# A change to a kernel

A Trainium2 kernel in raw Bass. Each change is traced through the code before it is run; then its result is given, and at the end why.

## The inputs

From the reference program:

~~~python
kernel_name = 'mk_gnn_preln_d4_gnn_r8_4be431'
~~~

The reference program's inputs, by name, type and shape:

~~~text
x: float32 [6250, 128]
src: int32 [106250]
dst: int32 [106250]
edge_attr_128: float32 [106250, 128]
L0_gnn_W1: float32 [128, 128]
L0_gnn_b1: float32 [128]
L0_gnn_W2: float32 [128, 128]
L0_gnn_b2: float32 [128]
L0_gnn_eps: float32 []
L1_gnn_W1: float32 [128, 128]
L1_gnn_b1: float32 [128]
L1_gnn_W2: float32 [128, 128]
L1_gnn_b2: float32 [128]
L1_gnn_gamma: float32 [128]
L1_gnn_beta: float32 [128]
L2_gnn_weight_l: float32 [128, 128]
L2_gnn_weight_r: float32 [128, 128]
L2_gnn_att: float32 [1, 4, 32]
L2_gnn_bias: float32 [128]
L3_gnn_W_gcn: float32 [128, 128]
L3_gnn_b_gcn: float32 [128]
L3_gnn_W_ln: float32 [128, 128]
~~~

## The kernel

This version passes the check below. Parts that the changes do not touch are left out, as marked.

~~~python
from contextlib import ExitStack
import concourse.bass as bass
from concourse import mybir
f32 = mybir.dt.float32
i32 = mybir.dt.int32
ALU = mybir.AluOpType
ACT = mybir.ActivationFunctionType
AX = mybir.AxisListType
P = 128
BIG = 1e30
LN_EPS = 1e-5
BN_EPS = 1e-5
# ... lines 13 to 16 left out
RING = 4
CB = 4
class Chain:
    def __init__(self, eng, sem):
        self.eng, self.sem, self.base, self.n = eng, sem, 0, 0
# ... lines 22 to 30 left out
    def one(self, ins):
        self.base += 1
        self.n = self.base
        ins.then_inc(self.sem, 1)
        self.eng.wait_ge(self.sem, self.n)
def build(nc, x, src, dst, edge_attr, g0_w1, g0_b1, g0_w2, g0_b2, g0_eps, g1_w1, g1_b1, g1_w2, g1_b2,
          g1_gamma, g1_beta, g2_wl, g2_wr, g2_att, g2_bias, g3_w, g3_b, g3_wln, out):
    N = x.shape[0]
    E = src.shape[0]
    ITERS = -(-E // (P * GT * RING))
    GROUPS = ITERS * RING
    T = GROUPS * GT
    NB = -(-N // P)
    CHUNKS = -(-(NB + 1) // CB)
    NBP = CHUNKS * CB
    NW = NBP * P
    CHAINS = 32
    SEG = T // CHAINS
    SL = SEG * P
    assert SEG * CHAINS == T and HEADS * CHAINS == P and N + P <= NW and CHUNKS % 2 == 1
    FULL = E // P
# ... lines 52 to 54 left out
    with ctx:
        def sb(name, shape, dt=f32):
            return ctx.enter_context(nc.sbuf_tensor(name, shape, dt))
        def sem(name):
            return ctx.enter_context(nc.semaphore(name))
        def dram(name, shape, dt=f32):
            return nc.dram_tensor(name, shape, dt, kind="Internal").ap()
        table = [dram(f"table{n}", [NW, P]) for n in range(4)]
        hl_table = dram("hl_table", [NW, P])
# ... lines 64 to 69 left out
        H = sb("H", [P, NBP, P])
        HT = sb("HT", [P, NW + 4])
        AD = sb("AD", [P, 2, NW + 4])
        ACC, DEG = AD[:, 0, :], AD[:, 1, :]
# ... lines 74 to 79 left out
        EA = sb("EA", [P, RING * GT, P])
        G = sb("G", [P, RING * GT, P])
        MSG = sb("MSG", [P, 2 * GT, P])
        OH = sb("OH", [P, RING * GT, P])
        OHT = OH[:, 2 * GT:4 * GT, :]
        EL = sb("EL", [P, T, HEADS])
        IDX = sb("IDX", [P, RING * GT], i32)
        ident = sb("ident", [P, P])
        iota_row = sb("iota_row", [P, P])
        ones = sb("ones", [P, P])
        W = {n: sb("w_" + n, [P, P]) for n in ("g0_1", "g0_2", "g1_1", "g1_2", "g3", "ln_raw", "ln")}
        WLR = sb("w_lr", [P, 2 * P])
# ... lines 92 to 98 left out
        consts = sb("consts", [P, 2])
# ... lines 100 to 104 left out
        LABEL = sb("LABEL", [P, NBP], i32)
        PS = ctx.enter_context(nc.psum_tensor("PS", [P, 8, GT * P], f32))
        S, F = HT[:, 0:SL], HT[:, SL:2 * SL]
        NEW = ACC[:, 0:SL + 1]
# ... lines 109 to 120 left out
        x_stage, pair, ea_stage = OH[:, 1, :], small[:, 0:2], EA[:, RING * GT - 1, :]
# ... lines 122 to 137 left out
        s_deg0 = sem("degrees_cleared")
# ... lines 139 to 142 left out
        s_dsd = sem("degree_roots_ready")
        s_ln = sem("norm_scales_ready")
        s_h = sem("h_ready")
        s_tab = sem("table_written")
        s_tp = sem("h_transposed")
        s_acc0 = sem("accumulator_started")
        s_ht = sem("ht_ready")
# ... lines 150 to 152 left out
        s_xj = [sem(f"xj_stored_{q}") for q in range(RING)]
# ... lines 154 to 158 left out
        s_mm = sem("group_products_done")
# ... lines 160 to 172 left out
        s_lk = sem("leaky_ready")
        s_lg = sem("logit_product_done")
# ... lines 175 to 180 stand in the diff
        s_scc = sem("scan_input_copied")
        s_seg = sem("scan_lines_loaded")
        s_cr = sem("chain_ends_ready")
# ... lines 184 to 192 left out
        s_out = sem("output_written")
# ... lines 194 to 205 left out
        s_sxw = sem("sort_rows_scattered")
# ... lines 207 to 210 left out
        s_sea = sem("sort_edge_rows_loaded")
        s_spw = sem("sort_pairs_scattered")
# ... lines 213 to 217 left out
        s_sdone = sem("sorted_tables_ready")
        s_us = sem("unsort_rows_stored")
# ... lines 220 to 229 stand in the diff
            here = GWIN[0:1, bass.ds(i * RING, RING)] if grouped else WIN[0:1, bass.ds(i * (RING * GT), RING * GT)]
            return nc.values_load_multi_w_load_instructions(
                here, engines=[which], min_val=0, max_val=N,
                skip_runtime_bounds_check_because="a window starts at a destination, or at N in the padding")[1]
        def chunks(eng, body):
            with eng.Fori(0, CHUNKS // 2) as j:
                body(2 * j, 0)
                body(2 * j + 1, 1)
            body(CHUNKS - 1, 0)
# ... lines 239 to 247 left out
        def either(eng, body):
            with eng.If(eng.value_load(flag[0:1, 1:2], min_val=0, max_val=1) != 0):
                body(False)
            with eng.Else():
                body(True)
# ... lines 253 to 258 stand in the diff
        @block.sync
        def _(sp):
            def edges(view, ap, n):
                full = FULL // P
                last = FULL - full * P
                sp.dma_start(view[:, 0:full, :], ap[0:full * P * P].rearrange("(g p f) -> p g f", p=P, f=P)).then_inc(s_raw, 16)
                sp.dma_start(view[0:last, full, :], ap[full * P * P:FULL * P].rearrange("(p f) -> p f", f=P)).then_inc(s_raw, 16)
                sp.dma_start(view[last:last + 1, full, 0:n - FULL * P], ap[FULL * P:n].unsqueeze(0)).then_inc(s_raw, 16)
# ... lines 267 to 270 left out
            sp.dma_start(X[:, 0:NB - 1, :], x[0:(NB - 1) * P, :].rearrange("(b p) f -> p b f", p=P)).then_inc(s_x, 16)
            sp.dma_start(X[0:REST, NB - 1, :], x[(NB - 1) * P:N, :]).then_inc(s_x, 16)
            for name, ap in (("g0_1", g0_w1), ("g0_2", g0_w2), ("g1_1", g1_w1), ("g1_2", g1_w2), ("g3", g3_w), ("ln_raw", g3_wln)):
                sp.dma_start(W[name][:], ap).then_inc(s_w, 16)
            sp.dma_start(WLR[:, 0:P], g2_wl).then_inc(s_w, 16)
            sp.dma_start(WLR[:, P:2 * P], g2_wr).then_inc(s_w, 16)
# ... lines 277 to 282 left out
            def by_tile(view, ap):
                whole = T // P
                return ((view[:, 0:whole], ap[0:whole * P * P].rearrange("(g p f) -> p g f", p=P, f=P)),
                        (view[0:T - whole * P, whole], ap[whole * P * P:T * P].rearrange("(p f) -> p f", f=P)))
# ... lines 287 to 293 stand in the diff
                sp.dma_start(ea_stage[0:E - FULL * P, :], edge_attr[FULL * P:E, :]).then_inc(s_sea, 16)
                sp.wait_ge(s_scl, 1)
                sp.wait_ge(s_spw, T * 16)
                sp.wait_ge(s_sew, (FULL + 1) * 16)
                sp.wait_ge(s_sxw, NBP * 16)
                sp.dma_start(X[:], sorted_x.rearrange("(b p) f -> p b f", p=P)).then_inc(s_sld, 16)
                whole = T // P
                sp.dma_start(sorted_in[:, 0:whole].rearrange("p g f two -> p g (f two)"),
                             sorted_pairs[0:whole * P * P, :].rearrange("(g p f) two -> p g (f two)", p=P, f=P)).then_inc(s_sld, 16)
                sp.dma_start(sorted_in[0:T - whole * P, whole].rearrange("p f two -> p (f two)"),
                             sorted_pairs[whole * P * P:T * P, :].rearrange("(p f) two -> p (f two)", f=P)).then_inc(s_sld, 16)
# ... lines 305 to 308 left out
            sp.dma_start(dst_line[T * P + 1:T * P + 2].unsqueeze(0), ends[:, 1:2]).then_inc(s_line, 16)
            def store_table(n, count):
                view = table[n].rearrange("(b p) f -> p b f", p=P)
                def one(c, _):
                    sp.wait_ge(s_h, c + (CHUNKS * count + 1))
                    sp.dma_start(view[:, bass.ds(c * CB, CB), :], nodes(H, c)).then_inc(s_tab, 16)
                chunks(sp, one)
            store_table(0, 0)
            def load_layer0(rows_of_edges):
                ea_view = rows_of_edges[0:FULL * P, :].rearrange("(t p) f -> p t f", p=P)
                def load_ea(i, q, tiles=GT):
                    sp.wait_ge(s_msg, i * RING + (q + 1))
                    sp.dma_start(EA[:, q * GT:q * GT + tiles, :], ea_view[:, bass.ds(i * (RING * GT) + q * GT, tiles), :]).then_inc(s_ea[q], 16)
# ... lines 322 to 328 left out
                sp.dma_start(EA[0:E - FULL * P, tail_slot, :], rows_of_edges[FULL * P:E, :]).then_inc(s_ea[tail_slot // GT], 16)
            with sp.If(disordered(sp) != 0):
                load_layer0(sorted_ea)
            with sp.Else():
                load_layer0(edge_attr)
            store_table(1, 1)
            sp.wait_ge(s_line, 16 * 4)
            sp.wait_ge(s_m2, 2 * CHUNKS)
            for off, where in ((1, NEW), (0, KEEP)):
# ... lines 338 to 352 stand in the diff
            def keep_xj(i, q):
                sp.wait_ge(s_gath[q], i * (16 * GT) + 16 * GT * (GA * ITERS + 1))
                sp.dma_start(xj_store[bass.ds(i * RING + q, 1), :, :].rearrange("a p f -> p (a f)"),
                             G[:, q * GT:(q + 1) * GT, :].rearrange("p k f -> p (k f)")).then_inc(s_xj[q], 16)
            def attention_loads(grouped):
# ... lines 358 to 366 left out
                for q in range(RING):
                    keep_xj(ITERS - 1, q)
            either(sp, attention_loads)
            sp.wait_ge(s_zz, GROUPS)
            def load_xj(i, q):
                sp.wait_ge(s_msg, i * RING + (GROUPS + q + 1))
# ... lines 373 to 387 stand in the diff
                def put_back(b, n):
                    sp.wait_ge(s_ug, b * 16 + 16)
                    sp.dma_start(out[bass.ds(b * P, n), :], G[0:n, 0, :]).then_inc(s_out, 16)
# ... lines 391 to 397 stand in the diff
                with sp.Fori(0, whole) as c:
                    sp.wait_ge(s_x1, c + 1)
                    sp.dma_start(out_view[:, bass.ds(c * CB, CB), :], nodes(X, c)).then_inc(s_out, 16)
                sp.wait_ge(s_x1, CHUNKS)
# ... lines 402 to 408 stand in the diff
            nc.gpsimd.memset(src_raw, 0)
# ... lines 410 to 412 left out
            nc.gpsimd.memset(X[:, NB - 1:NBP, :], 0.0).then_inc(s_pre, 1)
# ... lines 414 to 418 left out
            nc.gpsimd.memset(ident[:], 0.0).then_inc(s_pre, 1)
            pool.wait_ge(s_pre, 2)
            nc.gpsimd.affine_select(out=ident[:], in_=ident[:], compare_op=ALU.not_equal, fill=1.0, base=0,
                                    pattern=[[-1, P]], channel_multiplier=1).then_inc(s_pre, 1)
# ... lines 423 to 428 stand in the diff
                with pool.Fori(0, NBP) as b:
                    pool.wait_ge(s_sxs, b + 1)
                    settle(pool)
                    nc.gpsimd.indirect_dma_start(sorted_x, bass.IndirectOffsetOnAxis(IDX[:, 0:1], 0), x_stage, None).then_inc(s_sxw, 16)
                def place_pairs(t):
                    pool.wait_ge(s_sst, t + 1)
                    settle(pool)
                    nc.gpsimd.indirect_dma_start(sorted_pairs, bass.IndirectOffsetOnAxis(IDX[:, 0:1], 0), pair, None).then_inc(s_spw, 16)
                def place_rows(t):
                    pool.wait_ge(s_sea, t * 16 + 16)
                    settle(pool)
                    nc.gpsimd.indirect_dma_start(sorted_ea, bass.IndirectOffsetOnAxis(IDX[:, 0:1], 0), ea_stage, None).then_inc(s_sew, 16)
# ... lines 441 to 447 left out
                pool.wait_ge(s_spw, T * 16)
            def gather(n, before, ready):
                for s, value in ready:
                    pool.wait_ge(s, value)
                with pool.Fori(0, ITERS) as i:
                    for q in range(RING):
                        before(i, q)
                        pool.wait_ge(s_idx, i * RING + (n * GROUPS + q + 1))
                        settle(pool)
                        for k in range(GT):
                            slot = q * GT + k
                            nc.gpsimd.indirect_dma_start(
                                G[:, slot, :], None, table[n],
                                bass.IndirectOffsetOnAxis(IDX[:, slot:slot + 1], 0)).then_inc(s_gath[q], 16)
# ... lines 462 to 474 stand in the diff
                    pool.wait_ge(s_mm, mm(i * RING + (q - RING + AB * GROUPS)))
                    pool.wait_ge(s_ea[q], i * 16 + (ea_before(q) + 16))
                    weight = EL[:, bass.ds(i * (RING * GT) + q * GT, GT), :].rearrange("p k h -> p (k h)").unsqueeze(2).to_broadcast([P, GT * HEADS, HF])
# ... lines 478 to 489 stand in the diff
        @block.scalar
        def _(act):
            chain = Chain(act, s_achain)
            act.sem_inc(s_el, CREDIT)
# ... lines 494 to 502 stand in the diff
                        indices(n, i + 1, q)
                with act.Fori(peel, ITERS - 1) as i:
                    for q in range(RING):
                        body(i, q)
                        indices(n, i + 1, q)
                for q in range(RING):
                    body(ITERS - 1, q)
            def norm_rows(n, before=lambda c, par: None):
# ... lines 511 to 513 left out
                def deviations(u, size):
                    act.wait_ge(s_var, u + (n * UNITS + 1))
                    nc.scalar.activation(blocks(SD, u, size), MVS[:, bass.ds(u * (2 * CB), size * CB), 1], ACT.Sqrt,
                                         bias=consts[:, 0:1]).then_inc(s_sd, 1)
                def rows_of(u, size):
                    act.wait_ge(s_ln, u + (n * UNITS + 1))
                    for k in range(size * CB):
# ... lines 521 to 525 left out
                        if k % CB == CB - 1:
                            last.then_inc(s_h, 1)
# ... lines 528 to 542 left out
            def copy_transposed(n, to, what):
# ... lines 544 to 550 stand in the diff
                                     ACT.Relu, bias=cols[:, bias:bias + 1]).then_inc(s_z, 1)
# ... lines 552 to 554 left out
            def rectify(i, q):
# ... lines 556 to 564 stand in the diff
                nc.scalar.activation(wide(ACC, c), PS[:, 6 + par, :], ACT.Identity, bias=cols[:, B02:B02 + 1]).then_inc(s_y, 1)
            hidden_chunk(1, B11, 0, 0)
            with act.Fori(0, CHUNKS // 2) as j:
# ... lines 568 to 572 left out
            nc.scalar.activation(small[:, 4:5], small[:, 4:5], ACT.Sqrt).then_inc(s_bsd, 1)
            act.wait_ge(s_bns, 1)
# ... lines 575 to 596 stand in the diff
                nc.scalar.copy(OHT[:, b * GT:(b + 1) * GT, :].rearrange("p k f -> p (k f)"), PS[:, b, :]).then_inc(s_oht, 1)
            def copy_logits(i, q):
                b = q % 2
                act.wait_ge(s_lg, i * RING + (q + 1))
                nc.scalar.copy(EL[:, bass.ds(i * (RING * GT) + q * GT, GT), :],
                               PS[:, 4 + b, 0:GT * HEADS].rearrange("p (k h) -> p k h", h=HEADS)).then_inc(s_el, 1)
            def attend(i, q):
                if q < RING - 1:
                    copy_oht(i, q + 1)
                elif not isinstance(i, int) or i < ITERS - 1:
                    copy_oht(i + 1, 0)
# ... lines 608 to 613 stand in the diff
                    copy_logits(i - 1, RING - 1)
            copy_oht(0, 0)
            turns(GA, attend, 1)
            copy_logits(ITERS - 1, RING - 1)
            for n, g in enumerate(range(0, SEG, GT)):
                w = min(GT, SEG - g)
                act.wait_ge(s_sc, n + 1)
                nc.scalar.copy(S[:, g * P:(g + w) * P], PS[:, n % 2, 0:w * P]).then_inc(s_scc, 1)
# ... lines 622 to 641 stand in the diff
                nc.scalar.activation(MSG[:, par * GT:(par + 1) * GT, :], MSG[:, par * GT:(par + 1) * GT, :],
                                     ACT.Relu, bias=cols[:, B3:B3 + 1]).then_inc(s_z, 1)
            chunks(act, hidden3)
        @block.vector
        def _(dve):
# ... lines 647 to 652 stand in the diff
                nc.vector.tensor_copy(SRC[:], PS[:, 0:2, :].rearrange("p b f -> p (b f)")[:, 0:T])
                nc.vector.tensor_copy(LD[:], PS[:, 2:4, :].rearrange("p b f -> p (b f)")[:, 0:T])
                return nc.vector.tensor_copy(WIN[:], PS[0:1, 4:6, :].rearrange("p b f -> p (b f)")[:, 0:T])
# ... lines 656 to 680 left out
            with dve.If(disordered(dve) != 0):
# ... lines 682 to 715 left out
                step.one(nc.vector.tensor_copy(NEWID[:, N:NW], NODE[:, N:NW]))
                step.one(nc.vector.tensor_tensor(H[:], NEWID.rearrange("p (b f) -> p b f", f=P),
# ... lines 718 to 729 stand in the diff
                        cols_c = slice(c * CB * P, (c + 1) * CB * P)
                        dve.wait_ge(s_sp, t * CHUNKS + (c + 1))
                        nc.vector.tensor_tensor(PROD[:, cols_c], PLACE[:, cols_c], PS[:, 2 * (c % 2), :], ALU.add)
                        nc.vector.tensor_tensor(PLACE[:, cols_c], PLACE[:, cols_c], PS[:, 2 * (c % 2) + 1, :], ALU.add).then_inc(s_sq, 1)
# ... lines 734 to 745 stand in the diff
                step.one(nc.vector.memset(X[:], 0.0))
# ... lines 747 to 755 left out
            def group_windows(grouped):
                if grouped:
                    dve.wait_ge(s_awp, 1)
                    nc.vector.tensor_tensor(LD[:], LD[:], PS[:, 4:6, :].rearrange("p b f -> p (b f)")[:, 0:T], ALU.add).then_inc(s_awd, 1)
                    dve.wait_ge(s_awd, 1)
                else:
                    dve.sem_inc(s_awd, 1)
# ... lines 763 to 772 left out
            def norm(n, layer=None):
                bank = 4 if layer == 1 else 6
# ... lines 775 to 837 left out
            def turns(produce, consume, lead=1, windows=True):
                def all_turns(grouped):
                    starts = lambda i: window_starts(mybir.EngineType.DVE, i, grouped) if windows else None
                    for q in range(lead):
                        produce(0, q)
                    with dve.Fori(0, ITERS - 1) as i:
                        here = starts(i)
                        for q in range(RING):
                            produce(*((i, q + lead) if q + lead < RING else (i + 1, q + lead - RING)))
                            consume(i, q, here, grouped)
                    here = starts(ITERS - 1)
                    for q in range(RING):
                        if q + lead < RING:
                            produce(ITERS - 1, q + lead)
                        consume(ITERS - 1, q, here, grouped)
                if windows:
                    either(dve, all_turns)
                else:
                    all_turns(False)
# ... lines 857 to 896 left out
            chain.one(nc.vector.tensor_tensor(NEW, new_i, keep_i, ALU.not_equal))
# ... lines 898 to 905 stand in the diff
            def leaky(i, q, *_):
                b = q % 2
# ... lines 908 to 918 stand in the diff
            nc.vector.tensor_copy(F.rearrange("p (g h j) -> p g h j", g=SEG, h=HEADS), el_view).then_inc(s_sort, 1)
            dve.wait_ge(s_scc, -(-SEG // GT))
            resolved = [0]
            local = H[:, 0:SEG, :].rearrange("p b f -> p (b f)")
            def scan(gate, data, join, outward, backward, initial):
# ... lines 924 to 932 left out
                for h in range(HEADS):
                    data_h = carry_rows[0:1, h * CHAINS:(h + 1) * CHAINS]
                    gate_h = carry_rows[0:1, P + h * CHAINS:P + (h + 1) * CHAINS]
                    to = carry[0:1, h, 0:CHAINS] if backward else carry[0:1, h, 1:CHAINS + 1]
# ... lines 937 to 945 left out
            ahead, behind = NEW[:, 1:SL + 1], NEW[:, 0:SL]
# ... lines 947 to 973 left out
            dve.wait_ge(s_ht, 2 * CHUNKS)
            turns(produce3, lambda i, q, starts, grouped: add(i, q, A3, starts, grouped), 2)
            dve.wait_ge(s_add, added(4 * GROUPS - 1))
            def times_dinv(c, par):
                nc.vector.tensor_tensor(MSG[:, par * GT:(par + 1) * GT, :].rearrange("p k f -> p (k f)"),
                                        wide(ACC, c), wide(DEG, c), ALU.mult).then_inc(s_dv, 1)
# ... lines 980 to 987 left out
            with dve.Fori(0, CHUNKS // 2) as j:
                for par in range(2):
                    times_dinv(2 * j + (par + 1), 1 - par)
                    last_rows(2 * j + par, par)
# ... lines 992 to 998 stand in the diff
        def _(pe):
            pe.sem_inc(s_mm, CREDIT)
            pe.wait_ge(s_pre, 3)
            pe.wait_ge(s_f, 1)
            def transpose_edges():
                for g in range(TG):
                    bank, off = divmod(g * P, GT * P)
# ... lines 1006 to 1011 left out
            nc.tensor.transpose(PS[0:1, 7, 0:P], small[:, 6:7], ident[:]).then_inc(s_badt, 1)
            pe.wait_ge(s_flag, 1)
            with pe.If(disordered(pe) != 0):
                for g in range(TG):
                    bank, off = divmod(g * P, GT * P)
# ... lines 1017 to 1042 left out
            nc.tensor.transpose(PS[:, 6, 0:P], W["ln_raw"][:], ident[:]).then_inc(s_tp0, 1)
            pe.wait_ge(s_ix, 2)
# ... lines 1045 to 1059 stand in the diff
                        for q in range(RING):
                            b = q % 2
                            pe.wait_ge(s_add, added(i * RING + (q - 2 + a * GROUPS)))
                            ready(i, q)
                            buf, at = rows_of(q)
                            for k in range(GT):
                                to = slice(0, P) if grouped else slice(k * P, (k + 1) * P)
                                first, final = not grouped or k == 0, not grouped or k == GT - 1
                                last = nc.tensor.matmul(PS[:, 2 * b, to], buf[:, at + k, :], OH[:, q * GT + k, :], start=first, stop=final)
                                if degrees:
                                    last = nc.tensor.matmul(PS[:, 2 * b + 1, to], ones[:], OH[:, q * GT + k, :], start=first, stop=final)
                            last.then_inc(s_mm, 1)
# ... lines 1072 to 1078 stand in the diff
                pe.wait_ge(s_relu, i * RING + (q + 1))
            aggregate(A0, ready0)
            def perceptron_in(n, w):
                def one(c):
                    if c >= 2:
                        pe.wait_ge(s_z, n * CHUNKS + c - 1)
                    nc.tensor.matmul(PS[:, 4 + c % 2, :], W[w][:], ACC[:, c * CB * P:(c + 1) * CB * P], start=True, stop=True).then_inc(s_m1, 1)
                return one
            pe.wait_ge(s_add, added(GROUPS - 1))
            first = perceptron_in(0, "g0_1")
            first(0)
            for c in range(CHUNKS):
# ... lines 1091 to 1093 left out
                if c >= 2:
                    pe.wait_ge(s_rows, c - 1)
# ... lines 1096 to 1102 stand in the diff
                pe.wait_ge(s_gath[q], i * (16 * GT) + 16 * GT * (G1 * ITERS + 1))
            aggregate(A1, ready1, True, lambda q: (G, q * GT))
            pe.wait_ge(s_add, added(2 * GROUPS - 1))
# ... lines 1106 to 1115 left out
            for c in range(CHUNKS):
                pe.wait_ge(s_bn, c + 1)
                if c >= 2:
                    pe.wait_ge(s_rows, CHUNKS + c - 1)
                for k in range(CB):
# ... lines 1121 to 1136 stand in the diff
                if not (isinstance(i, int) and i * RING + q < 2):
                    pe.wait_ge(s_oht, i * RING + (q + 1 - 2))
                for k in range(GT):
                    last = nc.tensor.transpose(PS[:, b, k * P:(k + 1) * P], OH[:, b * GT + k, :], ident[:])
                last.then_inc(s_ohtp, 1)
            def sums(i, q, grouped):
# ... lines 1143 to 1146 left out
                pe.wait_ge(s_gath[q], i * (16 * GT) + 16 * GT * (GA * ITERS + 1))
# ... lines 1148 to 1152 left out
                for k in range(GT):
                    to = PS[:, 2 + b, k * P:(k + 1) * P]
# ... lines 1155 to 1193 left out
            for n in range(4):
# ... lines 1195 to 1198 left out
                nc.tensor.transpose(PS[:, 7, 0:1], carry_rows[:, 0:P], ident[0:1, 0:1]).then_inc(s_cit, 1)
# ... lines 1200 to 1207 left out
            def ready_b(i, q):
                ohs(3, i, q)
                pe.wait_ge(s_msg, i * RING + (GROUPS + CREDIT + q + 1))
            aggregate(AB, ready_b, False, lambda q: (G, q * GT))
            pe.wait_ge(s_add, added(3 * GROUPS - 1))
            for c in range(CHUNKS):
                if c >= 2:
                    pe.wait_ge(s_rows, 2 * CHUNKS + c - 1)
                for k in range(CB):
# ... lines 1217 to 1231 stand in the diff
            aggregate(A3, ready3, False, lambda q: (G, q * GT))
            for c in range(CHUNKS):
# ... lines 1234 to 1258 left out
~~~

## The check

Each version is built for the chip and then run in the instruction-level simulator with its race detector on. The run must end, and the outputs must be finite and agree with the reference within bounds. A version can fail by a data race, a semaphore race, a deadlock, NaN or inf, wrong values, a read of memory that it has not written, or a refusal by the build. The simulator fills memory that was never written with NaN and refuses most reads of bytes that still belong to an earlier tile.

## Change 1, to the kernel above

~~~diff
--- before.py
+++ after.py
@@ -175,6 +175,7 @@
         s_el = sem("logits_copied")
         s_lrp = sem("table_product_done")
         s_lrc = sem("table_rows_staged")
+        s_st3 = sem("layer3_start_product")
         s_lrt = [sem(f"staged_rows_written_{par}") for par in range(2)]
         s_sort = sem("logits_by_chain")
         s_sc = sem("scan_input_transposed")
@@ -220,10 +221,11 @@
         s_ui = sem("unsort_indices_ready")
         s_ug = sem("unsort_rows_gathered")
         CREDIT = 4
+        DMA_CREDIT = 16
         mm = lambda g: g + (CREDIT + 1)
         added = lambda g: g * GT + (GT * (CREDIT + 1))
-        lr_stored = lambda par: 32 * (CHUNKS // 2 + 1 - par)
-        g3_stored = lambda par: 48 * (CHUNKS // 2 + 1 - par)
+        HR, HL, G3T = range(3)
+        stored = lambda k, par: 16 * (k + 1) * (CHUNKS // 2 + 1 - par)
         def settle(eng):
             eng.sem_inc(s_settle, 1)
         def window_starts(which, i, grouped):
@@ -253,6 +255,10 @@
         tail_slot = FULL - (ITERS - 1) * RING * GT
         def ea_before(q):
             return 16 * ITERS + (16 if q == tail_slot // GT else 0)
+        ROOTS = -(-NW // ITERS)
+        assert ROOTS * (ITERS - 1) < NW
+        def roots_of(i):
+            return NW - ROOTS * (ITERS - 1) if isinstance(i, int) and i == ITERS - 1 else ROOTS
         A0, A1, AB, A3 = range(4)
         G0, G1, GA, G3 = range(4)
         block = ctx.enter_context(nc.Block())
@@ -287,7 +293,8 @@
             sp.wait_ge(s_flag, 1)
             with sp.If(disordered(sp) != 0):
                 sp.wait_ge(s_sxs, 1)
-                with sp.Fori(0, FULL) as t:
+                sp.dma_start(ea_stage, edge_attr[0:P, :]).then_inc(s_sea, 16)
+                with sp.Fori(1, FULL) as t:
                     sp.wait_ge(s_sew, t * 16)
                     sp.dma_start(ea_stage, edge_attr[bass.ds(t * P, P), :]).then_inc(s_sea, 16)
                 sp.wait_ge(s_sew, FULL * 16)
@@ -338,15 +345,16 @@
                 line = bass.AP(dst_line.tensor, off, [[SL, CHAINS], [1, SL + 1]])
                 for h in range(HEADS):
                     sp.dma_start(where[h * CHAINS:(h + 1) * CHAINS, :].bitcast(i32), line).then_inc(s_seg, 16)
-            hl_view = hl_table.rearrange("(b p) f -> p b f", p=P)
-            hr_view = table[2].rearrange("(b p) f -> p b f", p=P)
-            def store_lr(c, par):
-                sp.wait_ge(s_lrc, c + 1)
-                sp.dma_start(hl_view[:, bass.ds(c * CB, CB), :], EA[:, par * CB:(par + 1) * CB, :]).then_inc(s_lrt[par], 16)
-                sp.dma_start(hr_view[:, bass.ds(c * CB, CB), :], G[:, par * CB:(par + 1) * CB, :]).then_inc(s_lrt[par], 16)
-            chunks(sp, store_lr)
+            def store_staged(k, to, staging):
+                view = to.rearrange("(b p) f -> p b f", p=P)
+                def one(c, par):
+                    sp.wait_ge(s_lrc, c + (k * CHUNKS + 1))
+                    sp.dma_start(view[:, bass.ds(c * CB, CB), :], staging[:, par * CB:(par + 1) * CB, :]).then_inc(s_lrt[par], 16)
+                chunks(sp, one)
+            store_staged(HR, table[2], G)
+            store_staged(HL, hl_table, EA)
             for par in range(2):
-                sp.wait_ge(s_lrt[par], lr_stored(par))
+                sp.wait_ge(s_lrt[par], stored(HL, par))
             def load_windows(starts, q, grouped):
                 for k in range(1 if grouped else GT):
                     sp.dma_start(EA[:, q * GT + k, :], hl_table[bass.ds(starts[q if grouped else q * GT + k], P), :]).then_inc(s_win[q], 16)
@@ -373,15 +381,11 @@
                 sp.dma_start(EA[:, q * GT:(q + 1) * GT, :].rearrange("p k f -> p (k f)"),
                              xj_store[bass.ds(i * RING + q, 1), :, :].rearrange("a p f -> p (a f)")).then_inc(s_ea[q], 16)
             for q in range(RING):
-                sp.wait_ge(s_xj[q], 16 * ITERS)
+                sp.wait_ge(s_xj[q], 16 * ITERS + DMA_CREDIT)
             with sp.Fori(0, ITERS) as i:
                 for q in range(RING):
                     load_xj(i, q)
-            g3_view = table[3].rearrange("(b p) f -> p b f", p=P)
-            def store_g3(c, par):
-                sp.wait_ge(s_lrc, c + (CHUNKS + 1))
-                sp.dma_start(g3_view[:, bass.ds(c * CB, CB), :], G[:, par * CB:(par + 1) * CB, :]).then_inc(s_lrt[par], 16)
-            chunks(sp, store_g3)
+            store_staged(G3T, table[3], G)
             with sp.If(disordered(sp) != 0):
                 sp.wait_ge(s_x1, CHUNKS)
                 sp.dma_start(sorted_x.rearrange("(b p) f -> p b f", p=P), X[:]).then_inc(s_us, 16)
@@ -391,7 +395,7 @@
                 with sp.Fori(0, NB - 1) as b:
                     put_back(b, P)
                 put_back(NB - 1, REST)
-                sp.wait_ge(s_out, NB * 16)
+                sp.wait_ge(s_out, NB * 16 + DMA_CREDIT)
             with sp.Else():
                 whole = (NB - 1) // CB
                 out_view = out[0:(NB - 1) * P, :].rearrange("(b p) f -> p b f", p=P)
@@ -402,7 +406,7 @@
                 if whole * CB < NB - 1:
                     sp.dma_start(out_view[:, whole * CB:NB - 1, :], X[:, whole * CB:NB - 1, :]).then_inc(s_out, 16)
                 sp.dma_start(out[(NB - 1) * P:N, :], X[0:REST, NB - 1, :]).then_inc(s_out, 16)
-                sp.wait_ge(s_out, 16 * (whole + (whole * CB < NB - 1) + 1))
+                sp.wait_ge(s_out, 16 * (whole + (whole * CB < NB - 1) + 1) + DMA_CREDIT)
         @block.gpsimd
         def _(pool):
             nc.gpsimd.memset(dst_raw, N)
@@ -423,6 +427,7 @@
             nc.gpsimd.memset(DEG, 0.0).then_inc(s_deg0, 1)
             pool.wait_ge(s_flag, 1)
             with pool.If(disordered(pool) != 0):
+                pool.wait_ge(s_deg0, 1)
                 nc.gpsimd.iota(NODE, [[1, NW]], base=0, channel_multiplier=0, allow_small_or_imprecise_dtypes=True)
                 nc.gpsimd.affine_select(out=lower, in_=ones[:], compare_op=ALU.is_gt, fill=0.0, base=0,
                                         pattern=[[1, P]], channel_multiplier=-1).then_inc(s_scon, 1)
@@ -462,13 +467,13 @@
             gather(G0, lambda i, q: pool.wait_ge(s_msg, i * RING + (q + 1)), [(s_tab, 16 * CHUNKS)])
             gather(G1, lambda i, q: pool.wait_ge(s_mm, mm(i * RING + (q - RING + A1 * GROUPS))), [(s_tab, 32 * CHUNKS)])
             def attention_slot(i, q):
-                pool.wait_ge(s_xj[q], i * 16)
+                pool.wait_ge(s_xj[q], i * 16 + DMA_CREDIT)
                 pool.wait_ge(s_el, i * RING + (q + 1))
-            gather(GA, attention_slot, [(s_lrt[par], lr_stored(par)) for par in range(2)])
+            gather(GA, attention_slot, [(s_lrt[par], stored(HR, par)) for par in range(2)])
             pool.wait_ge(s_al, 1)
             nc.gpsimd.memset(ACC, 0.0).then_inc(s_az, 1)
             for q in range(RING):
-                pool.wait_ge(s_xj[q], 16 * ITERS)
+                pool.wait_ge(s_xj[q], 16 * ITERS + DMA_CREDIT)
             pool.wait_ge(s_alc, -(-SEG // GT))
             with pool.Fori(0, ITERS) as i:
                 for q in range(RING):
@@ -478,12 +483,12 @@
                     nc.gpsimd.tensor_tensor(G[:, q * GT:(q + 1) * GT, :].rearrange("p k (h f) -> p (k h) f", h=HEADS),
                                             EA[:, q * GT:(q + 1) * GT, :].rearrange("p k (h f) -> p (k h) f", h=HEADS),
                                             weight, ALU.mult).then_inc(s_msg, 1)
-            gather(G3, lambda i, q: pool.wait_ge(s_mm, mm(i * RING + (q - RING + A3 * GROUPS))), [(s_lrt[par], g3_stored(par)) for par in range(2)])
+            gather(G3, lambda i, q: pool.wait_ge(s_mm, mm(i * RING + (q - RING + A3 * GROUPS))), [(s_lrt[par], stored(G3T, par)) for par in range(2)])
             with pool.If(disordered(pool) != 0):
                 pool.wait_ge(s_us, 16)
                 with pool.Fori(0, NB) as b:
                     pool.wait_ge(s_ui, b + 1)
-                    pool.wait_ge(s_out, b * 16)
+                    pool.wait_ge(s_out, b * 16 + DMA_CREDIT)
                     settle(pool)
                     nc.gpsimd.indirect_dma_start(G[:, 0, :], None, sorted_x, bass.IndirectOffsetOnAxis(IDX[:, 0:1], 0)).then_inc(s_ug, 16)
                 pool.wait_ge(s_ug, NB * 16)
@@ -494,9 +499,10 @@
             def indices(n, i, q):
                 act.wait_ge(s_gath[q], i * (16 * GT) + 16 * GT * n * ITERS)
                 nc.scalar.copy(IDX[:, q * GT:(q + 1) * GT], SRC[:, bass.ds(i * (RING * GT) + q * GT, GT)]).then_inc(s_idx, 1)
-            def turns(n, body, peel=0):
+            def first_indices(n):
                 for q in range(RING):
                     indices(n, 0, q)
+            def turns(n, body, peel=0):
                 for i in range(peel):
                     for q in range(RING):
                         body(i, q)
@@ -544,7 +550,23 @@
                 def one(c, par):
                     act.wait_ge(s_tp, c + (n * CHUNKS + 1))
                     nc.scalar.copy(wide(to, c), PS[:, par, :]).then_inc(what, 1)
-                chunks(act, one)
+                return one
+            def stage_table(k, staging, bank, ahead=lambda c, par: None):
+                def one(c, par):
+                    act.wait_ge(s_lrp, c + (k * CHUNKS + 1))
+                    nc.scalar.copy(staging[:, par * CB:(par + 1) * CB, :].rearrange("p k f -> p (k f)"), PS[:, bank + par, :]).then_inc(s_lrc, 1)
+                free = lambda j, par: act.wait_ge(s_lrt[par], j * 16 + k * 16 * (CHUNKS // 2 + 1 - par))
+                ahead(0, 0)
+                for c in (0, 1):
+                    ahead(c + 1, 1 - c)
+                    one(c, c)
+                with act.Fori(1, CHUNKS // 2) as j:
+                    for par in range(2):
+                        ahead(2 * j + (par + 1), 1 - par)
+                        free(j, par)
+                        one(2 * j + par, par)
+                free(CHUNKS // 2, 0)
+                one(CHUNKS - 1, 0)
             def hidden_chunk(n, bias, c, par):
                 act.wait_ge(s_m1, c + (n * CHUNKS + 1))
                 nc.scalar.activation(MSG[:, par * GT:(par + 1) * GT, :].rearrange("p k f -> p (k f)"), PS[:, 4 + par, :],
@@ -556,9 +578,11 @@
                 act.wait_ge(s_msg, i * RING + (CREDIT + q + 1))
                 m = MSG[:, (q % 2) * GT:(q % 2 + 1) * GT, :]
                 nc.scalar.activation(m, m, ACT.Relu).then_inc(s_relu, 1)
+            first_indices(G0)
             turns(G0, rectify)
             norm_rows(1, lambda c, par: hidden_chunk(0, B01, c, par))
-            copy_transposed(1, ACC, s_acc0)
+            chunks(act, copy_transposed(1, ACC, s_acc0))
+            first_indices(G1)
             turns(G1, lambda i, q: None)
             def output1(c, par):
                 act.wait_ge(s_yp, c + 1)
@@ -575,22 +599,9 @@
             def batch_norm(c, _):
                 nc.scalar.activation(wide(ACC, c), wide(ACC, c), ACT.Identity, bias=small[:, 3:4], scale=small[:, 2:3]).then_inc(s_bn, 1)
             norm_rows(2, batch_norm)
-            copy_transposed(2, HT, s_ht)
-            def stage_lr(c, par):
-                act.wait_ge(s_lrp, c + 1)
-                nc.scalar.copy(EA[:, par * CB:(par + 1) * CB, :].rearrange("p (b s) f -> p b s f", s=2),
-                               PS[:, 4 + 2 * par:6 + 2 * par, :].rearrange("p b (s w f) -> p b w s f", s=2, w=2)[:, :, 0])
-                nc.scalar.copy(G[:, par * CB:(par + 1) * CB, :].rearrange("p (b s) f -> p b s f", s=2),
-                               PS[:, 4 + 2 * par:6 + 2 * par, :].rearrange("p b (s w f) -> p b w s f", s=2, w=2)[:, :, 1]).then_inc(s_lrc, 1)
-            stage_lr(0, 0)
-            stage_lr(1, 1)
-            with act.Fori(1, CHUNKS // 2) as j:
-                for par in range(2):
-                    act.wait_ge(s_lrt[par], j * 32)
-                    stage_lr(2 * j + par, par)
-            act.wait_ge(s_lrt[0], CHUNKS // 2 * 32)
-            stage_lr(CHUNKS - 1, 0)
-            nc.scalar.activation(DEG, DEG, ACT.Sqrt, bias=consts[:, 1:2]).then_inc(s_dsd, 1)
+            stage_table(HR, G, 4, copy_transposed(2, HT, s_ht))
+            first_indices(GA)
+            stage_table(HL, EA, 6)
             def copy_oht(i, q):
                 b = q % 2
                 act.wait_ge(s_ohtp, i * RING + (q + 1))
@@ -608,6 +619,9 @@
                 b = q % 2
                 act.wait_ge(s_zz, i * RING + (q + 1))
                 nc.scalar.mul(MSG[:, b * GT:(b + 1) * GT, :].rearrange("p k f -> p (k f)"), PS[:, 2 + b, :], SLOPE).then_inc(s_sl, 1)
+                if q == 0:
+                    some = DEG[:, bass.ds(i * ROOTS, roots_of(i))]
+                    nc.scalar.activation(some, some, ACT.Sqrt, bias=consts[:, 1:2]).then_inc(s_dsd, 1)
                 if q > 0:
                     copy_logits(i, q - 1)
                 elif not isinstance(i, int) or i > 0:
@@ -622,20 +636,12 @@
             act.wait_ge(s_sub, 1)
             nc.scalar.activation(S, S, ACT.Exp).then_inc(s_exp, 1)
             norm_rows(3)
-            def stage_g3(c, par):
-                nc.scalar.copy(G[:, par * CB:(par + 1) * CB, :].rearrange("p k f -> p (k f)"), PS[:, 4 + par, :]).then_inc(s_lrc, 1)
+            stage_table(G3T, G, 4)
+            first_indices(G3)
+            def start3(c, par):
+                act.wait_ge(s_st3, c + 1)
                 nc.scalar.copy(wide(ACC, c), PS[:, 6 + par, :]).then_inc(s_ht, 1)
-            for c in (0, 1):
-                act.wait_ge(s_lrp, CHUNKS + c + 1)
-                stage_g3(c, c)
-            with act.Fori(1, CHUNKS // 2) as j:
-                for par in range(2):
-                    act.wait_ge(s_lrt[par], j * 16 + lr_stored(par))
-                    act.wait_ge(s_lrp, j * 2 + (par + CHUNKS + 1))
-                    stage_g3(2 * j + par, par)
-            act.wait_ge(s_lrt[0], CHUNKS // 2 * 16 + lr_stored(0))
-            act.wait_ge(s_lrp, 2 * CHUNKS)
-            stage_g3(CHUNKS - 1, 0)
+            chunks(act, start3)
             turns(G3, lambda i, q: None)
             def hidden3(c, par):
                 act.wait_ge(s_dv, c + 1)
@@ -647,6 +653,8 @@
             chain = Chain(dve, s_chain)
             dve.sem_inc(s_msg, CREDIT)
             dve.sem_inc(s_add, GT * CREDIT)
+            for free in s_xj + [s_out]:
+                dve.sem_inc(free, DMA_CREDIT)
             def relative():
                 return nc.vector.tensor_tensor(loc_f, dst_f, dst_f[:, :, 0:1].to_broadcast([P, TG, P]), ALU.subtract)
             def edge_tables():
@@ -718,12 +726,15 @@
                                                  ident[:].unsqueeze(1).to_broadcast([P, NBP, P]), ALU.mult))
                 step.one(nc.vector.tensor_reduce(SD[:], H[:], AX.X, ALU.add))
                 step.one(nc.vector.tensor_copy(LABEL[:], SD[:]))
-                with dve.Fori(0, NBP) as b:
-                    dve.wait_ge(s_sxw, b * 16)
+                def stage_rows(b):
                     nc.vector.tensor_copy(IDX[:, 0:1], LABEL[:, bass.ds(b, 1)])
                     nc.vector.tensor_copy(x_stage.unsqueeze(1), X[:, bass.ds(b, 1), :]).then_inc(s_sxs, 1)
+                stage_rows(0)
+                with dve.Fori(1, NBP) as b:
+                    dve.wait_ge(s_sxw, b * 16)
+                    stage_rows(b)
                 dve.wait_ge(s_sxw, NBP * 16)
-                with dve.Fori(0, T) as t:
+                def place(t):
                     step.at(t, 8)
                     hits(HITS, LD, t).then_inc(s_soh, 1)
                     for c in range(CHUNKS):
@@ -734,12 +745,16 @@
                     dve.wait_ge(s_sq, t * CHUNKS + (CHUNKS + 2))
                     step.link(nc.vector.tensor_tensor(PROD, PROD, HITS, ALU.mult))
                     step.link(nc.vector.tensor_reduce(small[:, 2:3], PROD, AX.X, ALU.add))
-                    dve.wait_ge(s_spw, t * 16)
+                    if not isinstance(t, int):
+                        dve.wait_ge(s_spw, t * 16)
                     chosen(pair[:, 1:2], NEWID, t)
                     step.link(hits(HITS, SRC, t))
                     chosen(pair[:, 0:1], NEWID, t)
                     step.link(nc.vector.tensor_copy(IDX[:, 0:1], small[:, 2:3]))
                     nc.vector.memset(small[:, 3:4], 0.0).then_inc(s_sst, 1)
+                place(0)
+                with dve.Fori(1, T) as t:
+                    place(t)
                 step.done(T, 8)
                 nc.vector.memset(DEG, 0.0)
                 nc.vector.memset(H[:], 0.0)
@@ -898,8 +913,6 @@
             chain.one(nc.vector.tensor_scalar(KEEP, NEW, -1.0, 1.0, ALU.mult, ALU.add))
             chain.one(nc.vector.tensor_scalar(NEW, NEW, -BIG, None, ALU.mult))
             add_bias(1)
-            ROOTS = -(-NW // ITERS)
-            assert ROOTS * (ITERS - 1) < NW
             def produce_a(i, q):
                 dve.wait_ge(s_ohtp, i * RING + (q + 1 - 2)) if (isinstance(i, int) and i * RING + q >= 2) or not isinstance(i, int) else None
                 onehot(i, q, q % 2)
@@ -908,11 +921,10 @@
                 dve.wait_ge(s_sl, i * RING + (q + 1))
                 m = MSG[:, b * GT:(b + 1) * GT, :].rearrange("p k f -> p (k f)")
                 nc.vector.tensor_tensor(m, m, PS[:, 2 + b, :], ALU.max).then_inc(s_lk, 1)
-                if q == 0:
-                    n = NW - ROOTS * (ITERS - 1) if isinstance(i, int) and i == ITERS - 1 else ROOTS
-                    some = DEG[:, bass.ds(i * ROOTS, n)]
+                if q == 2:
+                    dve.wait_ge(s_dsd, i + 1)
+                    some = DEG[:, bass.ds(i * ROOTS, roots_of(i))]
                     nc.vector.reciprocal(some, some)
-            dve.wait_ge(s_dsd, 1)
             turns(produce_a, leaky, 2, windows=False)
             el_view = EL[:].rearrange("p (j g) h -> p g h j", g=SEG)
             dve.wait_ge(s_el, GROUPS + CREDIT)
@@ -992,7 +1004,8 @@
             last_rows(CHUNKS - 1, 0)
             chain.done(CHUNKS, links)
             with dve.If(disordered(dve) != 0):
-                with dve.Fori(0, NB) as b:
+                nc.vector.tensor_copy(IDX[:, 0:1], LABEL[:, 0:1]).then_inc(s_ui, 1)
+                with dve.Fori(1, NB) as b:
                     dve.wait_ge(s_ug, b * 16)
                     nc.vector.tensor_copy(IDX[:, 0:1], LABEL[:, bass.ds(b, 1)]).then_inc(s_ui, 1)
         @block.tensor
@@ -1045,15 +1058,19 @@
             def block_of(buf, c, k):
                 at = (c * CB + k) * P
                 return buf[:, at:at + P]
-            def transpose_h(n, taken, per):
-                for c in range(CHUNKS):
-                    pe.wait_ge(s_h, n * CHUNKS + c + 1)
-                    if c >= 2:
-                        for s, before in taken:
-                            pe.wait_ge(s, before + c - 1)
-                    for k in range(CB):
-                        last = nc.tensor.transpose(PS[:, c % 2, k * P:(k + 1) * P], H[:, c * CB + k, :], ident[:])
-                    last.then_inc(s_tp, 1)
+            def transpose_chunk(n, c, copied, before):
+                pe.wait_ge(s_h, n * CHUNKS + c + 1)
+                if c >= 2:
+                    pe.wait_ge(copied, before + c - 1)
+                for k in range(CB):
+                    last = nc.tensor.transpose(PS[:, c % 2, k * P:(k + 1) * P], H[:, c * CB + k, :], ident[:])
+                last.then_inc(s_tp, 1)
+            def table_chunk(k, c, bank, w):
+                if c >= 2:
+                    pe.wait_ge(s_lrc, k * CHUNKS + c - 1)
+                for b in range(CB):
+                    last = nc.tensor.matmul(PS[:, bank + c % 2, b * P:(b + 1) * P], block_of(HT, c, b), w, start=True, stop=True)
+                last.then_inc(s_lrp, 1)
             def aggregate(a, ready, degrees=False, rows_of=lambda q: (MSG, (q % 2) * GT)):
                 def all_turns(grouped):
                     with pe.Fori(0, ITERS) as i:
@@ -1072,7 +1089,8 @@
                 either(pe, all_turns)
             def ohs(n, i, q):
                 pe.wait_ge(s_oh, i * RING + (n * GROUPS + q + 1))
-            transpose_h(0, [(s_acc0, 0)], 1)
+            for c in range(CHUNKS):
+                transpose_chunk(0, c, s_acc0, 0)
             pe.wait_ge(s_acc0, CHUNKS)
             def ready0(i, q):
                 ohs(0, i, q)
@@ -1096,7 +1114,8 @@
                 for k in range(CB):
                     last = nc.tensor.matmul(PS[:, 6 + c % 2, k * P:(k + 1) * P], MSG[:, (c % 2) * GT + k, :], W["g0_2"][:], start=True, stop=True)
                 last.then_inc(s_m2, 1)
-            transpose_h(1, [(s_acc0, CHUNKS)], 1)
+            for c in range(CHUNKS):
+                transpose_chunk(1, c, s_acc0, CHUNKS)
             pe.wait_ge(s_acc0, 2 * CHUNKS)
             def ready1(i, q):
                 ohs(1, i, q)
@@ -1121,16 +1140,15 @@
                     to = PS[:, 4 + c % 2, k * P:(k + 1) * P]
                     last = nc.tensor.matmul(to, block_of(ACC, c, k), ident[:], start=True, stop=True)
                 last.then_inc(s_m2, 1)
-            transpose_h(2, [(s_ht, 0)], 1)
+            transpose_chunk(2, 0, s_ht, 0)
             for c in range(CHUNKS):
+                if c + 1 < CHUNKS:
+                    transpose_chunk(2, c + 1, s_ht, 0)
                 pe.wait_ge(s_ht, c + 1)
-                if c >= 2:
-                    pe.wait_ge(s_lrc, c - 1)
-                for k in range(CB):
-                    last = nc.tensor.matmul(PS[:, 4 + 2 * (c % 2) + k // 2, (k % 2) * 2 * P:(k % 2 + 1) * 2 * P],
-                                            block_of(HT, c, k), WLR[:], start=True, stop=True)
-                last.then_inc(s_lrp, 1)
-            pe.wait_ge(s_lrc, CHUNKS)
+                table_chunk(HR, c, 4, WLR[:, P:2 * P])
+            for c in range(CHUNKS):
+                table_chunk(HL, c, 6, WLR[:, 0:P])
+            pe.wait_ge(s_lrc, 2 * CHUNKS)
             def flip(i, q):
                 b = q % 2
                 ohs(2, i, q)
@@ -1217,15 +1235,16 @@
                     to = PS[:, 6 + c % 2, k * P:(k + 1) * P]
                     last = nc.tensor.matmul(to, block_of(ACC, c, k), ident[:], start=True, stop=True)
                 last.then_inc(s_m2, 1)
-            transpose_h(3, [(s_acc0, 2 * CHUNKS)], 1)
+            transpose_chunk(3, 0, s_acc0, 2 * CHUNKS)
             for c in range(CHUNKS):
+                if c + 1 < CHUNKS:
+                    transpose_chunk(3, c + 1, s_acc0, 2 * CHUNKS)
                 pe.wait_ge(s_acc0, 2 * CHUNKS + c + 1)
+                table_chunk(G3T, c, 4, W["g3"][:])
+            for c in range(CHUNKS):
                 if c >= 2:
-                    pe.wait_ge(s_lrc, CHUNKS + c - 1)
                     pe.wait_ge(s_ht, CHUNKS + c - 1)
-                for k in range(CB):
-                    nc.tensor.matmul(PS[:, 4 + c % 2, k * P:(k + 1) * P], block_of(HT, c, k), W["g3"][:], start=True, stop=True)
-                nc.tensor.matmul(PS[:, 6 + c % 2, :], W["g3"][:], HT[:, c * CB * P:(c + 1) * CB * P], start=True, stop=True).then_inc(s_lrp, 1)
+                nc.tensor.matmul(PS[:, 6 + c % 2, :], W["g3"][:], HT[:, c * CB * P:(c + 1) * CB * P], start=True, stop=True).then_inc(s_st3, 1)
             def ready3(i, q):
                 ohs(4, i, q)
                 pe.wait_ge(s_gath[q], i * (16 * GT) + 16 * GT * (G3 * ITERS + 1))
~~~

### Trace

1. Hunks in order.
   - New semaphore `s_st3`.
   - `DMA_CREDIT = 16`; `lr_stored`/`g3_stored` become `stored(k, par) = 16*(k+1)*(CHUNKS//2+1-par)`.
   - `ROOTS`/`roots_of` move up.
   - SP peels the first `ea_stage` load.
   - SP replaces paired `store_lr` by `store_staged(HR, table[2], G)` then `store_staged(HL, hl_table, EA)`, all on `s_lrt[par]`; layer 3 uses `G3T`.
   - `s_xj` and `s_out` waits gain 16; Vector adds the credit.
   - Pool waits `s_deg0`; its gathers wait `stored(HR, par)` and `stored(G3T, par)`.
   - ACT gets `first_indices`, `stage_table`, per-turn `Sqrt` on DEG, and `start3`.
   - Vector peels sort loops; the reciprocal moves to `q == 2`.
   - PE splits `transpose_h` into `transpose_chunk`/`table_chunk`: banks 0-1, 4-5 for HR and G3T, 6-7 for HL and the layer-3 start.

2. DMA credit. Vector runs `for free in s_xj + [s_out]: dve.sem_inc(free, DMA_CREDIT)`. At i = 0 Pool waits `s_xj[q] >= 16`, met by the credit; `keep_xj` for that slot issues only after `s_gath[q]`, hence after Pool passed. At i = 1 it waits 32, the credit plus one store. The end is `16*ITERS + 16`, the full total. For `s_out`, turn b waits `16b + 16`, with one `put_back` between turns. The Trainium skill's DMA page advises a DMA semaphore to be 0 at first DMA use. Is that broken harmfully? Every wait here counts the credit plus completed stores, and the gather path orders the credit ahead of the first `s_xj` store. No ambiguous count is shown.

3. Sort peels. SP issues tile 0 without a wait on `s_sew`, then t = 1 waits `s_sew >= 16`; Pool still waits `t*16+16`. Vector's `stage_rows(0)` gives `s_sxs` 1, b = 1 waits `s_sxw >= 16`, and the last wait is `NBP*16`. `place(0)` omits only a wait of zero. Unsort index 0 gives `s_ui` 1 and b = 1 waits `s_ug >= 16`. Helpers such as `step.at` are left out. The visible counts agree.

4. DEG roots. ACT at `q == 0` waits `s_zz`, issues the `mul`, then `Sqrt` on the slice `i*ROOTS` and increments `s_dsd`. Vector at `q == 2` waits `s_dsd >= i+1`. Could Vector wait for ACT while ACT waits for that reciprocal? ACT's `attend(i,0)` precedes `attend(i,2)`, and Vector reaches `leaky(i,2)` only after `s_sl` for (i,2), so the root has already been issued. The last slice is `NW - ROOTS*(ITERS-1)` on both engines. Closed by `dve.wait_ge(s_dsd, i + 1)`.

5. PE against ACT in HR. PE issues t0, t1, waits `s_ht >= 1`, product 0; then t2 waits `s_ht >= 1`, waits `s_ht >= 2`, product 1; t3 waits `s_ht >= 2`. ACT does ahead 0, ahead 1, one 0, ahead 2, one 1, then in j: ahead 2j+1, one 2j, ahead 2j+2, one 2j+1, finally one CHUNKS-1. No cycle appears: t1 and t2 need no table copy, and product c >= 2 waits `s_lrc >= c-1`. Transposes alternate banks 0/1 and products 4/5. HL uses 6/7 with `s_lrc >= CHUNKS + c - 1`, and the flips wait `s_lrc >= 2*CHUNKS`, so the product banks have been read before they are reused.

6. Layer 3. `stage_table(G3T, G, 4)` has no `ahead`; PE waits `s_acc0`, whose layer-3 increments lie in left-out lines, as they did for the earlier `transpose_h(3, ...)`. `start3` waits `s_st3 >= c+1`; PE waits `s_ht >= CHUNKS + c - 1` before reusing bank 6 or 7. CHUNKS earlier `s_ht` increments plus CHUNKS here give the `2*CHUNKS` Vector awaits. The order is PE product, ACT copy, PE reuse: consistent.

7. Staging slots. HR chunk 2j+par waits `s_lrt[par] >= 16j`, HL waits `16j + 16*(CHUNKS//2+1-par)`. Take CHUNKS = 5: par 0 has chunks 0, 2, 4, and par 1 has 1, 3. HL chunk 2 waits `s_lrt[0] >= 16 + 48 = 64`: three HR stores plus HL store 0, exactly everything issued by then. Chunk 4 waits 80. The free waits each require the whole issued total, so they are unambiguous. `stored(HL,0)` = 96 and `stored(HL,1)` = 64 are totals too.

8. The gather's wait is different: `gather(GA, ..., [(s_lrt[par], stored(HR, par)) ...])`, again with CHUNKS = 5: `s_lrt[0] >= 48` and `s_lrt[1] >= 32`. Can HL stores be issued on those semaphores before the HR stores finish? After HR chunk 4's copy, ACT runs `first_indices(GA)` (waiting only on `s_gath` of the previous layer), then HL chunk 0, where `for c in (0, 1)` calls `ahead` and `one` without `free`. `one` waits only `s_lrp >= 6`; PE's `table_chunk(HL, 0, 6, ...)` waits on no store. SP's `one` for HL chunk 0 waits `s_lrc >= 6`, then issues a DMA with `.then_inc(s_lrt[0], 16)`.

9. Thus HR store 4 (the 48) and HL store 0 (the 64) can both be in flight on `s_lrt[0]`. Does issue from one SP queue order them? The Trainium skill's DMA page says completion is not FIFO per issuing engine, and that two in-flight DMAs sharing a semaphore let a wait pass on a mixture of their increments. So 32 plus HL's 16 can satisfy 48 while HR store 4 is unfinished. `s_lrt[1]` has the same shape: HR store 3 against HL store 1, threshold 32.

10. Does another wait hold Pool until HL is over? `attention_slot` waits `s_xj >= 16` (credit) and `s_el >= q+1` (credit of 4 for q = 0..3). `s_idx` comes from `first_indices(GA)`, issued before `stage_table(HL, ...)`. SP's wait for `stored(HL, par)` stands on SP, not Pool. Nothing printed closes it. The removed version paired hl and hr stores in `lr_stored = 32*(...)`, a complete total with no later store before that wait.

11. Consequence: Pool's gather may read `table[2]` rows not yet landed, and overwrite G slots that HR store 4 is still reading. Both accesses rely on the ambiguous wait.

12. The G3T gather waits `stored(G3T, par)`, the final total, and SP had waited for all HL stores first; that one closes.

13. Weighing: deadlock, bank use and root order close. The open place is Pool's wait on `stored(HR, par)`, reachable by HL increments on the same semaphore. The data hazard follows from it, so the semaphore race is the forecast first failure, unless the detector treats SP's DMAs as completing in order.

Verdict before the run: it fails with a semaphore race (chance of passing: 17 in 100).

### Result

The version failed with a semaphore race.

~~~text
SemaphoreRace: Pool (I-1235) waits for semaphore $166 staged_rows_written_0 >= 112, which can be met by SP (I-372) (incremented it to 16), SP (I-372) (incremented it to 32), SP (I-372) (incremented it to 48), SP (I-372) (incremented it to 64), SP (I-372) (incremented it to 80), SP (I-372) (incremented it to 96), SP (I-386) (incremented it to 112) and also by SP (I-372) (incremented it to 16), SP (I-372) (incremented it to 32), SP (I-372) (incremented it to 48), SP (I-372) (incremented it to 64), SP (I-372) (incremented it to 80), SP (I-372) (incremented it to 96), SP (I-403) (incremented it to 128): on hardware the wait may pass after either.
~~~

## Trying a fix

Steps 8 and 9 found it: Pool's `staged_rows_written_0 >= 112` is `stored(HR, 0)`, seven stores. SP's I-386 fits the last HR store and I-403 an HL store, either of which can fill the count. SP must complete the HR counts before issuing HL, for both parities.

~~~diff
--- before.py
+++ after.py
@@ -353,4 +353,6 @@
                 chunks(sp, one)
             store_staged(HR, table[2], G)
+            for par in range(2):
+                sp.wait_ge(s_lrt[par], stored(HR, par))
             store_staged(HL, hl_table, EA)
             for par in range(2):
~~~

Every HL increment now follows the counted HR increments, so neither can stand in for the other in Pool's waits at 112 and 96. SP waits only for stores already issued, and ACT's first HL slot wait needs a store SP then reaches, so no cycle appears. G3T already follows the full HL totals. The remaining risk is a fault in left-out lines, such as `step.at` in the peeled sort or the norm's banks, that this message hid. Chance of passing: 84 in 100.

The patched version passed the check.

The run confirms that ordering HL's stores behind the HR totals on both parities clears the race, and that no later fault fails the check; the patched version was not run on a chip. The fault is cured with more order than needed: HL's first stores no longer overlap the HR stores still in flight. Separate semaphores for the two passes would keep that overlap. The other hunks were not tested alone.

## Why change 1 failed

For a wait for at least a count, an uncounted increment is safe when it is ordered after the wait, or after the increments that the wait counted. The first HL increment on each parity had neither order. The removed `store_lr` put both tables' stores before the full total `32 * (CHUNKS // 2 + 1 - par)`. By the Trainium skill's DMA page a chip is exposed too: Pool could gather `table[2]` rows not landed.

The trace in hindsight. The forecast before the run was right. Steps 8 and 9 decided it, and they hold.

The trial value CHUNKS = 5 gave 48; the run's threshold is 16 * 7, which corresponds to CHUNKS = 13, with the same shape. Step 13's doubt about whether the detector treats SP's DMAs as completing in order is settled for these two increments: it does not. Step 9's twin on parity 1 (threshold 96 at CHUNKS = 13) is not named by the message; the patched version closes it too. Steps 3 and 6 leaned on left-out lines for `step.at` and layer 3's `s_acc0`; the patched version retains both changes and passes.

To carry over. When a change adds or moves increments on a semaphore, as in splitting one store loop into two passes, check each wait for at least a count on it: every increment that the wait does not count but that can stand in for one it counts must be ordered after the wait or after the increments it counts. Issue order on one DMA queue gives neither.
